# A change to a kernel

A Trainium2 kernel in Tile for eight cores. Each change is traced through the code before it is run; then its result is given, and at the end why.

## The inputs

From the reference program:

~~~python
kernel_name = 'mk_xattn_ffn_d1_seqx_r4_dd53a2'
~~~

The reference program's inputs, by name, type and shape, before any split over the cores:

~~~text
x: bfloat16 [16, 100, 256]
ctx_1024: bfloat16 [16, 361, 256]
L0_xattn_q_w: bfloat16 [256, 256]
L0_xattn_q_b: bfloat16 [256]
L0_xattn_k_w: bfloat16 [256, 256]
L0_xattn_k_b: bfloat16 [256]
L0_xattn_v_w: bfloat16 [256, 256]
L0_xattn_v_b: bfloat16 [256]
L0_xattn_o_w: bfloat16 [256, 256]
L0_xattn_o_b: bfloat16 [256]
L0_ffn_router_w: bfloat16 [8, 256]
L0_ffn_gate_w: bfloat16 [8, 1024, 256]
L0_ffn_up_w: bfloat16 [8, 1024, 256]
L0_ffn_down_w: bfloat16 [8, 256, 1024]
~~~

## The kernel

This version passes the check below. Lines that stand in the diff are not repeated here, as marked.

~~~python
import ml_dtypes
import numpy as np
from concourse import mybir
import concourse.bass as bass
G = ("core_a", "core_b", "hbm")
AF = mybir.ActivationFunctionType
ALU = mybir.AluOpType
AX = mybir.AxisListType
BF = mybir.dt.bfloat16
F32 = mybir.dt.float32
C = 80
KT = C // 16
NS = 8 * C
SPLIT = [(lo, min(lo + 512, NS)) for lo in range(0, NS, 512)]
GROUPS = [list(range(8))]
def input_shard_spec():
    return {
        "x": (G, None, None),
        "ctx_1024": (G, None, None),
        "L0_ffn_gate_w": (G, None, None),
# ... lines 21 to 28 stand in the diff
    p = np.arange(128)
    c[:, FOLD : FOLD + 128] = (p[:, None] // 32 == p[None, :] // 32) & (p[:, None] % 16 == p[None, :] % 16)
    freqs = 1.0 / 10000.0 ** (np.arange(8, dtype=np.float64) / 8)
    d = p % 16
    ang = np.arange(100)[None, :] * freqs[d % 8][:, None]
    sgn = np.where(d < 8, -1.0, 1.0)[:, None]
    tab = np.where((p % 32 < 16)[:, None], np.cos(ang), sgn * np.sin(ang))
    c[:, TABK : TABK + 100] = tab
    c[:, TABQ : TABQ + 100] = 0.25 * tab
    q = np.arange(100)
    diff = q[:, None] - q[None, :]
    c[:100, MASK : MASK + 100] = np.where((diff >= 0) & (diff <= 64), 0.0, -1e30)
    c[:100, TRI : TRI + 100] = q[:, None] < q[None, :]
    c[:, IOTA : IOTA + C] = np.arange(C)[None, :] - 256.0
    for h in range(8):
        for r in range(32):
            dd = r if r < 16 else (r - 16 + 8) % 16
            c[h * 16 + dd, PERM + h * 32 + r] = 1.0
    return c.astype(ml_dtypes.bfloat16)
def kernel(tc, ins, outs):
    from contextlib import ExitStack
    nc = tc.nc
# ... lines 51 to 76 stand in the diff
        nc.sync.dma_start_transpose(out=gT[:], in_=ins["L0_ffn_gate_w"][0])
# ... lines 78 to 95 stand in the diff
            def sm():
                return psB.tile([128, 512], F32, name="sm", tag="sm")
            def smb():
# ... lines 99 to 104 stand in the diff
            xn = T([100, 2, 256], BF, "xn")
            for b in range(2):
                nc.vector.bn_stats(out=st1[:, b], in_=xb[:, b])
            for b in range(2):
# ... lines 109 to 241 stand in the diff
            )
# ... lines 243 to 330 stand in the diff
            cc.wait_inc(cc.sems[0], inc, acquire=[xe[:]])
        PT = T([128, KT, 2, 100], BF, "PT")
        with tc.psum_pool(name="psP", bufs=1) as psP:
            pp = psP.tile([128, KT, 2, 100], BF, name="pp")
            for k in range(KT):
# ... lines 336 to 341 stand in the diff
        nc.vector.tensor_scalar_max(cn[:], sw[:, 1:2], 1.0)
        nc.vector.reciprocal(out=cn[:], in_=cn[:])
        mw = T([128, 1], F32, "mw")
        nc.vector.tensor_mul(mw[:], sw[:, 0:1], cn[:])
        hT = T([128, 8, NS], BF, "hT")
        eo = T([128, KT, 256], BF, "eo")
        with tc.psum_pool(name="psF", bufs=3) as psF, tc.sbuf_pool(name="sg", bufs=3) as sgp:
            for i in range(8):
                ps = []
                for w in (gT, uT):
                    t = psF.tile([128, NS], F32, name="gu", tag="gu")
                    for c in range(2):
                        for lo, hi in SPLIT:
                            k0, k1 = lo // 128, hi // 128
                            nc.tensor.matmul(t[:, lo:hi], w[:, c, i * 128 : i * 128 + 128], xe[:, :, c * C + 16 * k0 : c * C + 16 * k1].rearrange("p e (k s) -> p k e s", s=16), start=(c == 0), stop=(c == 1))
                    ps.append(t)
                sg = sgp.tile([128, NS], BF, name="sg")
                nc.scalar.activation(out=sg[:], in_=ps[0][:], func=AF.Silu)
                nc.vector.tensor_tensor(out=hT[:, i], in0=sg[:], in1=ps[1][:], op=ALU.mult)
            for k in range(KT):
                t = psF.tile([128, 256], F32, name="dn", tag="gu")
                for i in range(8):
                    nc.tensor.matmul(t[:], hT[:, i, 128 * k : 128 * k + 128], dT[:, i], start=(i == 0), stop=(i == 7))
                if k % 2:
                    nc.vector.tensor_scalar_mul(eo[:, k], t[:], mw[:])
                else:
                    nc.scalar.mul(eo[:, k], t[:], mw[:])
        ret = T([128, KT, 256], BF, "ret")
        with tc.collective(replica_groups=GROUPS, shared_outs=[ret[:]], sems=1) as cc:
            inc = cc.remote_dma_broadcast_einops(ret[:], eo[:], remote_sem=cc.sems[0], rearrange="R (S k) j f -> S (R k) j f")
            cc.wait_inc(cc.sems[0], inc, acquire=[ret[:]])
        fin = T([100, 2, 256], BF, "fin")
        for h in range(2):
            for k in range(KT):
                nc.tensor.matmul(x2[0:100, h], PT[:, k, h], ret[:, k], start=False, stop=(k == KT - 1), skip_group_check=True)
            (nc.scalar.copy if h == 0 else nc.vector.tensor_copy)(fin[:, h], x2[0:100, h])
        allo = T([100, 2, 8, 256], BF, "allo")
        with tc.collective(replica_groups=GROUPS, shared_outs=[allo[:]], sems=1) as cc:
            inc = cc.remote_dma_broadcast_einops(allo[:], fin[:], remote_sem=cc.sems[0], repeat="R p h f -> S p h R f")
            cc.wait_inc(cc.sems[0], inc, acquire=[allo[:]])
        out = outs[0][:, :, :].flatten().rearrange("(h p f) -> p h f", h=2, p=100)
        nc.sync.dma_start(out=out, in_=allo[:].rearrange("p h s f -> p h (s f)"))
~~~

## The check

Each version is built for the chip and then run in the instruction-level simulator with its race detector on. The run must end, and the outputs must be finite and agree with the reference within bounds. A version can fail by a data race, a semaphore race, a deadlock, NaN or inf, wrong values, a read of memory that it has not written, or a refusal by the build. The simulator fills memory that was never written with NaN and refuses most reads of bytes that still belong to an earlier tile. Tile gives a tile its slot at its first write; tiles of one tag take their slots in the order in which the code first writes them, while other ready work may be reordered; a deadlock over slots is found when the kernel is built.

## Change 1, to the kernel above

~~~diff
--- before.py
+++ after.py
@@ -21,8 +21,8 @@
         "L0_ffn_up_w": (G, None, None),
         "L0_ffn_down_w": (G, None, None),
     }
-IDENT, FOLD, TABQ, TABK, MASK, TRI, IOTA, PERM = 0, 128, 256, 356, 456, 556, 656, 736
-NCONST = PERM + 256
+IDENT, PERM, FOLD, TABQ, TABK, MASK, TRI, IOTA = 0, 128, 384, 512, 612, 712, 812, 912
+CUT1, CUT2, NCONST = FOLD, MASK, IOTA + C
 def _consts():
     c = np.zeros((128, NCONST), np.float32)
     c[:, IDENT : IDENT + 128] = np.eye(128)
@@ -51,26 +51,31 @@
     x_in, ctx_in = ins["x"], ins["ctx_1024"]
     cdram = nc.inline_tensor(_consts(), name="consts_tab")
     with ExitStack() as es:
+        es.enter_context(tc.manual_schedule())
         pool = es.enter_context(tc.sbuf_pool(name="sbuf", bufs=1))
         def T(shape, dt, name):
             return pool.tile(shape, dt, name=name)
         xb = T([100, 2, 256], BF, "xb")
+        cb = T([100, 2, 256], BF, "cb")
+        cst = T([128, CUT1], BF, "cst")
+        cst2 = T([128, CUT2 - CUT1], BF, "cst2")
+        cst3 = T([128, NCONST - CUT2], BF, "cst3")
+        wn = {k: T([128, 2, 256], BF, "wn" + k) for k in "qkvo"}
+        brow = T([1, 4, 256], BF, "brow")
+        rwn = T([8, 256], BF, "rwn")
+        def load_w(k, eng):
+            eng.dma_start(out=wn[k][:], in_=ins[f"L0_xattn_{k}_w"].rearrange("(c p) d -> p c d", p=128))
         nc.sync.dma_start(out=xb[:], in_=x_in.rearrange("b s d -> s b d"))
-        cst = T([128, NCONST], BF, "cst")
-        nc.scalar.dma_start(out=cst[:], in_=cdram[:, :])
-        cb = T([100, 2, 256], BF, "cb")
-        nc.sync.dma_start(out=cb[:], in_=ctx_in[:, 0:100, :].rearrange("b s d -> s b d"))
-        wn = {}
-        for k, eng in (("k", nc.scalar), ("q", nc.sync), ("v", nc.sync), ("o", nc.sync)):
-            wn[k] = T([128, 2, 256], BF, "wn" + k)
-            eng.dma_start(out=wn[k][:], in_=ins[f"L0_xattn_{k}_w"].rearrange("(c p) d -> p c d", p=128))
-        brow = T([1, 4, 256], BF, "brow")
-        for i, k in enumerate("qkvo"):
+        nc.scalar.dma_start(out=cst[:], in_=cdram[:, 0:CUT1])
+        load_w("k", nc.sync)
+        nc.scalar.dma_start(out=cb[:], in_=ctx_in[:, 0:100, :].rearrange("b s d -> s b d"))
+        load_w("q", nc.sync)
+        nc.sync.dma_start(out=cst2[:], in_=cdram[:, CUT1:CUT2])
+        load_w("v", nc.sync)
+        nc.sync.dma_start(out=cst3[:], in_=cdram[:, CUT2:NCONST])
+        load_w("o", nc.sync)
+        for i, k in ((1, "k"), (0, "q"), (2, "v")):
             nc.gpsimd.dma_start(out=brow[:, i, :], in_=ins[f"L0_xattn_{k}_b"][:].unsqueeze(0))
-        rwn = T([8, 256], BF, "rwn")
-        nc.gpsimd.dma_start(out=rwn[:], in_=ins["L0_ffn_router_w"][:, :])
-        obc = T([8, 256], BF, "obc")
-        nc.gpsimd.dma_start(out=obc[:], in_=ins["L0_xattn_o_b"][:].unsqueeze(0).broadcast_to([8, 256]))
         gT = T([128, 2, 1024], BF, "gT")
         uT = T([128, 2, 1024], BF, "uT")
         dT = T([128, 8, 256], BF, "dT")
@@ -78,18 +83,34 @@
         nc.sync.dma_start_transpose(out=uT[:], in_=ins["L0_ffn_up_w"][0])
         nc.sync.dma_start_transpose(out=dT[:], in_=ins["L0_ffn_down_w"][0])
         ident = cst[:, IDENT : IDENT + 128]
-        fold = cst[:, FOLD : FOLD + 128]
         perm = cst[:, PERM : PERM + 256]
+        fold = cst2[:, 0:128]
+        tabs = {"q": cst2[:, TABQ - CUT1 : TABQ - CUT1 + 100], "k": cst2[:, TABK - CUT1 : TABK - CUT1 + 100]}
+        mask = cst3[0:100, 0:100]
+        tri = cst3[0:100, TRI - CUT2 : TRI - CUT2 + 100]
+        iota = cst3[0:100, IOTA - CUT2 : IOTA - CUT2 + C]
+        junk = T([128, 512], BF, "junk")
+        nc.vector.memset(junk[:], 0.0)
         ones = T([128, 200], BF, "ones")
         nc.vector.memset(ones[:], 1.0)
-        onesf = T([8, 100], F32, "onesf")
-        nc.vector.memset(onesf[:], 1.0)
         mhalf = T([128, 2], F32, "mhalf")
-        nc.gpsimd.memset(mhalf[:], -0.5)
+        nc.vector.memset(mhalf[:], -0.5)
+        onesF = T([100, 128], F32, "onesF")
+        nc.vector.memset(onesF[:], 1.0)
         vaug = T([100, 2, 16, 17], BF, "vaug")
-        nc.gpsimd.memset(vaug[:], 1.0)
+        nc.vector.memset(vaug[:], 1.0)
+        def table(func):
+            nc.scalar.preload_act_table(func)
+        table(AF.Exp)
         pay1 = T([128, 8, 25, 4], BF, "pay1")
-        xres = None
+        cat = T([128, 8, 25, 4], BF, "cat")
+        RA = T([128, 272], BF, "RA")
+        RB = T([128, 272], BF, "RB")
+        XA = T([128, 144], BF, "XA")
+        XB = T([128, 144], BF, "XB")
+        BR = T([1, 272], BF, "BR")
+        w2v = (RA[:, 0:16], RB[:, 256:272])
+        rwv = (XA[:, 0:16], XB[:, 128:144])
         with tc.psum_pool(name="psA", bufs=3) as psA, tc.psum_pool(name="psB", bufs=2) as psB:
             def big():
                 return psA.tile([128, 2, 512], F32, name="big", tag="big")
@@ -99,6 +120,18 @@
                 return psB.tile([128, 1024], BF, name="smb", tag="sm")
             def tr(out, in_, n):
                 nc.tensor.transpose(out, in_, ident[0:n, 0:n])
+            def warm(n, t):
+                for _ in range(n):
+                    nc.tensor.matmul(t, junk[:, 0:128], junk[:], start=True, stop=True)
+            wps = sm()
+            warm(8, wps[:])
+            bp = T([1, 2, 16, 32], BF, "bp")
+            bsrc = brow[:, 0:2, :].rearrange("p k (h d) -> p k h d", h=16)
+            for i in (1, 0):
+                nc.gpsimd.tensor_copy(bp[:, i, :, 0:16], bsrc[:, i])
+                nc.gpsimd.tensor_copy(bp[:, i, :, 16:24], bsrc[:, i, :, 8:16])
+                nc.gpsimd.tensor_copy(bp[:, i, :, 24:32], bsrc[:, i, :, 0:8])
+            bpf = bp[:].rearrange("p k h r -> p k (h r)")
             st1 = T([100, 2, 6], F32, "st1")
             mv1 = T([100, 2, 2], F32, "mv1")
             rs1 = T([100, 2], F32, "rs1")
@@ -109,133 +142,170 @@
                 nc.vector.bn_aggr(out=mv1[:, b], in_=st1[:, b])
             nc.vector.tensor_scalar_add(rs1[:], mv1[:, :, 1], 1e-5)
             nc.gpsimd.tensor_tensor(out=rs1[:], in0=rs1[:], in1=mhalf[0:100, :], op=ALU.pow)
-            for b in range(2):
-                nc.vector.tensor_scalar(out=xn[:, b], in0=xb[:, b], scalar1=mv1[:, b, 0:1], scalar2=rs1[:, b : b + 1], op0=ALU.subtract, op1=ALU.mult)
-            wT = {}
-            for k in "kq":
-                wT[k] = T([128, 2, 512], BF, "wT" + k)
+            wT = {k: T([128, 2, 512 if k in "kq" else 256], BF, "wT" + k) for k in "kqv"}
+            def permute_w(k):
                 ps = big()
                 for c in range(2):
                     for oc in range(2):
                         nc.tensor.matmul(ps[:, c, oc * 256 : oc * 256 + 256], wn[k][:, oc, c * 128 : c * 128 + 128], perm, start=True, stop=True)
-                nc.scalar.copy(out=wT[k][:], in_=ps[:])
-            for k in "vo":
-                wT[k] = T([128, 2, 256], BF, "wT" + k)
-                ps = smb()
-                for c in range(2):
-                    for oc in range(2):
-                        tr(ps[:, c * 256 + oc * 128 : c * 256 + oc * 128 + 128], wn[k][:, oc, c * 128 : c * 128 + 128], 128)
-                nc.vector.tensor_copy(wT[k][:], ps[:, 0:512].rearrange("p (c o) -> p c o", c=2))
-            bp = T([1, 2, 16, 32], BF, "bp")
-            bsrc = brow[:, 0:2, :].rearrange("p k (h d) -> p k h d", h=16)
-            nc.gpsimd.tensor_copy(bp[:, :, :, 0:16], bsrc)
-            nc.gpsimd.tensor_copy(bp[:, :, :, 16:24], bsrc[:, :, :, 8:16])
-            nc.gpsimd.tensor_copy(bp[:, :, :, 24:32], bsrc[:, :, :, 0:8])
-            bpf = bp[:].rearrange("p k h r -> p k (h r)")
-            def transpose_tokens(src, name):
+                return ps
+            def transpose_tokens(src):
                 ps = smb()
                 pv = ps[:, 0:400].rearrange("p (c t) -> p c t", c=2)
                 for c in range(2):
                     for b in range(2):
                         tr(pv[:, c, b * 100 : b * 100 + 100], src[:, b, c * 128 : c * 128 + 128], 100)
                 return pv
+            def transpose_w(k):
+                ps = smb()
+                for c in range(2):
+                    for oc in range(2):
+                        tr(ps[:, c * 256 + oc * 128 : c * 256 + oc * 128 + 128], wn[k][:, oc, c * 128 : c * 128 + 128], 128)
+                return ps[:, 0:512].rearrange("p (c o) -> p c o", c=2)
+            pay = lambda c: pay1[:].rearrange("p S j c -> p c j S")[:, c]
+            ps = permute_w("k")
+            nc.scalar.copy(out=wT["k"][:, 0], in_=ps[:, 0])
+            nc.vector.tensor_copy(wT["k"][:, 1], ps[:, 1])
             ctxT = T([128, 2, 200], BF, "ctxT")
-            nc.vector.tensor_copy(ctxT[:], transpose_tokens(cb, "c"))
-            xnT = T([128, 2, 200], BF, "xnT")
-            nc.vector.tensor_copy(xnT[:], transpose_tokens(xn, "x"))
-            for_pay = lambda lo: pay1[:].rearrange("p S j c -> p c j S")[:, lo : lo + 2]
-            nc.vector.tensor_copy(for_pay(2), transpose_tokens(xb, "r").rearrange("p c (j S) -> p c j S", S=8))
-            def proj(k, i, src, tab):
+            nc.scalar.copy(out=ctxT[:], in_=transpose_tokens(cb))
+            ps = permute_w("q")
+            nc.scalar.copy(out=wT["q"][:], in_=ps[:])
+            for b in range(2):
+                nc.vector.tensor_scalar(out=xn[:, b], in0=xb[:, b], scalar1=mv1[:, b, 0:1], scalar2=rs1[:, b : b + 1], op0=ALU.subtract, op1=ALU.mult)
+            def proj(k, i, src):
                 ps = big()
                 for g in range(4):
                     o = ps[:, g // 2, (g % 2) * 200 : (g % 2) * 200 + 200]
                     for c in range(2):
                         nc.tensor.matmul(o, wT[k][:, c, g * 128 : g * 128 + 128], src[:, c, :], start=(c == 0), stop=False)
                     nc.tensor.matmul(o, bpf[:, i, g * 128 : g * 128 + 128], ones[0:1, 0:200], start=False, stop=True)
-                out = T([128, 2, 400], BF, "rot" + k)
-                nc.vector.tensor_tensor(
-                    out=out[:].rearrange("p t (a s) -> p t a s", a=4),
-                    in0=ps[:, :, 0:400].rearrange("p t (a s) -> p t a s", a=4),
-                    in1=cst[:, tab : tab + 100].unsqueeze(1).unsqueeze(1).broadcast_to([128, 2, 4, 100]),
-                    op=ALU.mult,
-                )
-                return out
-            kt = proj("k", 1, ctxT, TABK)
+                return ps
+            def rope(k, ps, out):
+                for t in range(2):
+                    nc.vector.tensor_tensor(
+                        out=out[:, t].rearrange("p (a s) -> p a s", a=4),
+                        in0=ps[:, t, 0:400].rearrange("p (a s) -> p a s", a=4),
+                        in1=tabs[k].unsqueeze(1).broadcast_to([128, 4, 100]),
+                        op=ALU.mult,
+                    )
+            psk = proj("k", 1, ctxT)
+            xnT = T([128, 2, 200], BF, "xnT")
+            nc.vector.tensor_copy(xnT[:], transpose_tokens(xn))
+            kt = T([128, 2, 400], BF, "kt")
+            rope("k", psk, kt)
+            psq = proj("q", 0, xnT)
             psk = big()
+            kd = T([128, 2, 400], BF, "kd")
             for t in range(2):
                 nc.tensor.matmul(psk[:, t, 0:400], fold, kt[:, t, :], start=True, stop=True)
-            kd = T([128, 2, 400], BF, "kd")
-            nc.scalar.copy(out=kd[:], in_=psk[:, :, 0:400])
-            qt = proj("q", 0, xnT, TABQ)
+                nc.scalar.copy(out=kd[:, t], in_=psk[:, t, 0:400])
+            qt = T([128, 2, 400], BF, "qt")
+            rope("q", psq, qt)
+            mask4 = mask.unsqueeze(1).broadcast_to([100, 4, 100])
+            nm = T([100, 4, 8], BF, "nm")
+            prob = T([100, 4, 8, 100], BF, "prob")
+            probT = T([100, 4, 8, 100], BF, "probT")
+            rs = T([100, 2, 16], F32, "rs")
+            ctxn = T([100, 2, 256], BF, "ctxn")
+            SS, avs = {}, {}
+            def scores(it):
+                b, jp = it // 2, it % 2
+                S = SS[it] = big()
+                for jj in range(2):
+                    nc.tensor.matmul(S[0:100, jj, 0:400], ident[0:100, 0:100], mask4, start=True, stop=False, skip_group_check=True)
+                for g in range(4):
+                    for jj in range(2):
+                        r = 32 * (2 * jp + jj)
+                        o = (g % 2) * 200 + b * 100
+                        nc.tensor.matmul(S[0:100, jj, g * 100 : g * 100 + 100], qt[r : r + 32, g // 2, o : o + 100], kd[r : r + 32, g // 2, o : o + 100], start=False, stop=False, skip_group_check=True)
+                nc.vector.tensor_reduce(out=nm[:, it].rearrange("p (j g) -> p j g", j=2), in_=S[0:100, :, 0:400].rearrange("p j (g k) -> p j g k", g=4), axis=AX.X, op=ALU.max, negate=True)
+            def expo(it):
+                S = SS[it]
+                for jj in range(2):
+                    nc.tensor.matmul(S[0:100, jj, 0:400], ident[0:100, 0:100], nm[:, it, 4 * jj : 4 * jj + 4].unsqueeze(2).broadcast_to([100, 4, 100]), start=False, stop=True, skip_group_check=True)
+                nc.scalar.activation(out=prob[:, it].rearrange("p (j g) k -> p j (g k)", j=2), in_=S[0:100, :, 0:400], func=AF.Exp)
+            def transp(it):
+                pT = smb()
+                for hh in range(8):
+                    tr(pT[0:100, hh * 100 : hh * 100 + 100], prob[:, it, hh], 100)
+                pv = pT[0:100, 0:800].rearrange("p (h q) -> p h q", h=8)
+                nc.scalar.copy(out=probT[:, it, 0:4], in_=pv[:, 0:4])
+                nc.vector.tensor_copy(probT[:, it, 4:8], pv[:, 4:8])
+            def av(b):
+                t = sm()
+                for jp in range(2):
+                    for hh in range(8):
+                        h = (hh % 4) * 4 + 2 * jp + hh // 4
+                        nc.tensor.matmul(t[0:100, h * 17 : h * 17 + 17], probT[:, 2 * b + jp, hh], vaug[:, b, h, :], start=True, stop=True)
+                avv = t[0:100, 0:272].rearrange("p (h d) -> p h d", h=16)
+                nc.vector.reciprocal(out=rs[:, b], in_=avv[:, :, 16])
+                nc.vector.tensor_tensor(out=ctxn[:, b].rearrange("p (h d) -> p h d", h=16), in0=avv[:, :, 0:16], in1=rs[:, b].unsqueeze(2).broadcast_to([100, 16, 16]), op=ALU.mult)
+            scores(0)
+            scores(1)
+            nc.scalar.copy(out=wT["v"][:], in_=transpose_w("v"))
+            expo(0)
             for b in range(2):
                 ps = sm()
                 for c in range(2):
                     nc.tensor.matmul(ps[0:100, 0:256], ctxT[:, c, b * 100 : b * 100 + 100], wT["v"][:, c, :], start=(c == 0), stop=False)
                 nc.tensor.matmul(ps[0:100, 0:256], ones[0:1, 0:100], brow[:, 2, :], start=False, stop=True)
                 nc.scalar.copy(out=vaug[:, b, :, 0:16], in_=ps[0:100, 0:256].rearrange("p (h d) -> p h d", h=16))
-            mask4 = cst[0:100, MASK : MASK + 100].unsqueeze(1).broadcast_to([100, 4, 100])
-            nm = T([100, 2, 2, 8], F32, "nm")
-            prob = T([100, 2, 2, 8, 100], BF, "prob")
-            probT = T([100, 2, 2, 8, 100], BF, "probT")
-            rs = T([100, 2, 16], F32, "rs")
-            ctxn = T([100, 2, 256], BF, "ctxn")
-            for b in range(2):
-                avs = []
-                for jp in range(2):
-                    S = big()
-                    for jj in range(2):
-                        nc.tensor.matmul(S[0:100, jj, 0:400], ident[0:100, 0:100], mask4, start=True, stop=False, skip_group_check=True)
-                    for g in range(4):
-                        for jj in range(2):
-                            r = 32 * (2 * jp + jj)
-                            o = (g % 2) * 200 + b * 100
-                            nc.tensor.matmul(S[0:100, jj, g * 100 : g * 100 + 100], qt[r : r + 32, g // 2, o : o + 100], kd[r : r + 32, g // 2, o : o + 100], start=False, stop=(g == 3), skip_group_check=True)
-                    sv = S[0:100, :, 0:400].rearrange("p j (g k) -> p j g k", g=4)
-                    nc.vector.tensor_reduce(out=nm[:, b, jp].rearrange("p (j g) -> p j g", j=2), in_=sv, axis=AX.X, op=ALU.max, negate=True)
-                    for hh in range(8):
-                        nc.scalar.activation(out=prob[:, b, jp, hh], in_=sv[:, hh // 4, hh % 4, :], func=AF.Exp, bias=nm[:, b, jp, hh : hh + 1])
-                    pT = smb()
-                    for hh in range(8):
-                        tr(pT[0:100, hh * 100 : hh * 100 + 100], prob[:, b, jp, hh], 100)
-                    nc.vector.tensor_copy(probT[:, b, jp], pT[0:100, 0:800].rearrange("p (h q) -> p h q", h=8))
-                av = sm()
-                for h in range(16):
-                    g, j = h // 4, h % 4
-                    nc.tensor.matmul(av[0:100, h * 17 : h * 17 + 17], probT[:, b, j // 2, (j % 2) * 4 + g], vaug[:, b, h, :], start=True, stop=True)
-                avv = av[0:100, 0:272].rearrange("p (h d) -> p h d", h=16)
-                nc.vector.reciprocal(out=rs[:, b], in_=avv[:, :, 16])
-                nc.vector.tensor_tensor(out=ctxn[:, b].rearrange("p (h d) -> p h d", h=16), in0=avv[:, :, 0:16], in1=rs[:, b].unsqueeze(2).broadcast_to([100, 16, 16]), op=ALU.mult)
-            nc.vector.tensor_copy(for_pay(0), transpose_tokens(ctxn, "a").rearrange("p c (j S) -> p c j S", S=8))
+            scores(2)
+            expo(1)
+            transp(0)
+            scores(3)
+            transp(1)
+            expo(2)
+            av(0)
+            transp(2)
+            expo(3)
+            transp(3)
+            av(1)
+            table(AF.Silu)
+            pv = transpose_tokens(ctxn).rearrange("p c (j S) -> p c j S", S=8)
+            nc.vector.tensor_copy(pay(0), pv[:, 0])
+            nc.scalar.copy(out=pay(1), in_=pv[:, 1])
+            nc.gpsimd.dma_start(out=rwn[:], in_=ins["L0_ffn_router_w"][:, :])
+            nc.gpsimd.dma_start(out=brow[:, 3, :], in_=ins["L0_xattn_o_b"][:].unsqueeze(0))
+            pv = transpose_tokens(xb).rearrange("p c (j S) -> p c j S", S=8)
+            nc.scalar.copy(out=pay(2), in_=pv[:, 0])
+            nc.vector.tensor_copy(pay(3), pv[:, 1])
+            pv = transpose_w("o")
+            nc.scalar.copy(out=RA[:, 16:272], in_=pv[:, 0])
+            nc.vector.tensor_copy(RB[:, 0:256], pv[:, 1])
+            nc.gpsimd.tensor_copy(XA[:, 16:144], ident)
+            nc.gpsimd.tensor_copy(XB[:, 0:128], ident)
             rsum = T([8, 1], F32, "rsum")
+            rwc = T([8, 256], F32, "rwc")
+            rhl = T([8, 2, 256], BF, "rhl")
             nc.vector.tensor_reduce(out=rsum[:], in_=rwn[:], axis=AX.X, op=ALU.add)
-            nc.vector.tensor_scalar_mul(rsum[:], rsum[:], 1.0 / 256.0)
-            rwc = T([8, 256], F32, "rwc")
-            nc.vector.tensor_scalar(out=rwc[:], in0=rwn[:], scalar1=rsum[:], scalar2=None, op0=ALU.subtract)
-            rhl = T([8, 2, 256], BF, "rhl")
-            nc.vector.tensor_copy(rhl[:, 0], rwc[:])
-            nc.vector.tensor_tensor(out=rhl[:, 1], in0=rwc[:], in1=rhl[:, 0], op=ALU.subtract)
-            obp = T([8, 256], F32, "obp")
-            nc.vector.tensor_mul(obp[:], rwc[:], obc[:])
-            obs = T([8, 1], F32, "obs")
-            nc.vector.tensor_reduce(out=obs[:], in_=obp[:], axis=AX.X, op=ALU.add)
-            obd = T([8, 8], F32, "obd")
-            nc.vector.tensor_scalar(out=obd[:], in0=ident[0:8, 0:8], scalar1=obs[:], scalar2=None, op0=ALU.mult)
+            nc.gpsimd.tensor_scalar_mul(rsum[:], rsum[:], 1.0 / 256.0)
+            nc.gpsimd.tensor_scalar(out=rwc[:], in0=rwn[:], scalar1=rsum[:], scalar2=None, op0=ALU.subtract)
+            nc.gpsimd.tensor_copy(rhl[:, 0], rwc[:])
+            nc.gpsimd.tensor_tensor(out=rhl[:, 1], in0=rwc[:], in1=rhl[:, 0], op=ALU.subtract)
+            nc.gpsimd.tensor_copy(BR[:, 16:272], brow[:, 3, :])
             ps = smb()
             for c in range(2):
                 for hl in range(2):
                     o = (c * 2 + hl) * 8
                     tr(ps[:, o : o + 8], rhl[:, hl, c * 128 : c * 128 + 128], 8)
-            rwT = T([128, 2, 2, 8], BF, "rwT")
-            nc.vector.tensor_copy(rwT[:].rearrange("p c l e -> p (c l e)"), ps[:, 0:32])
+            for c in range(2):
+                nc.vector.tensor_copy(rwv[c], ps[:, 16 * c : 16 * c + 16])
             ps = sm()
             for ic in range(2):
                 for n, (oc, hl) in enumerate(((0, 0), (1, 0), (0, 1), (1, 1))):
-                    nc.tensor.matmul(ps[:, ic * 8 : ic * 8 + 8], wn["o"][:, oc, ic * 128 : ic * 128 + 128], rwT[:, oc, hl], start=(n == 0), stop=(n == 3))
-            w2 = T([128, 2, 2, 8], BF, "w2")
-            psv = ps[:, 0:16].rearrange("p (c e) -> p c e", c=2)
-            nc.vector.tensor_copy(w2[:, :, 0], psv)
-            nc.vector.tensor_tensor(out=w2[:, :, 1], in0=psv, in1=w2[:, :, 0], op=ALU.subtract)
-        cat = T([128, 8, 25, 4], BF, "cat")
+                    nc.tensor.matmul(ps[:, ic * 8 : ic * 8 + 8], wn["o"][:, oc, ic * 128 : ic * 128 + 128], rwv[oc][:, hl * 8 : hl * 8 + 8], start=(n == 0), stop=(n == 3))
+            for c in range(2):
+                nc.tensor.matmul(ps[:, 16 + c : 17 + c], brow[:, 3, c * 128 : c * 128 + 128], ones[0:1, 0:1], start=True, stop=True)
+            for c in range(2):
+                nc.vector.tensor_copy(w2v[c][:, 0:8], ps[:, 8 * c : 8 * c + 8])
+                nc.vector.tensor_tensor(out=w2v[c][:, 8:16], in0=ps[:, 8 * c : 8 * c + 8], in1=w2v[c][:, 0:8], op=ALU.subtract)
+            obT = T([128, 2], BF, "obT")
+            nc.vector.tensor_copy(obT[:], ps[:, 16:18])
+            for n, (c, hl) in enumerate(((0, 0), (1, 0), (0, 1), (1, 1))):
+                nc.tensor.matmul(ps[0:1, 32:40], obT[:, c : c + 1], rwv[c][:, hl * 8 : hl * 8 + 8], start=(n == 0), stop=(n == 3))
+            nc.vector.tensor_copy(BR[:, 0:8], ps[0:1, 32:40])
+            nc.vector.tensor_tensor(out=BR[:, 8:16], in0=ps[0:1, 32:40], in1=BR[:, 0:8], op=ALU.subtract)
         with tc.collective(replica_groups=GROUPS, shared_outs=[cat[:]], sems=1) as cc:
             inc = cc.remote_dma_broadcast_einops(
                 cat[:].rearrange("p R j c -> p R (j c)"), pay1[:].rearrange("p S j c -> p S (j c)"), remote_sem=cc.sems[0], rearrange="R p S f -> S p R f"
@@ -243,88 +313,91 @@
             cc.wait_inc(cc.sems[0], inc, acquire=[cat[:]])
         es2 = es.enter_context(ExitStack())
         psX = es2.enter_context(tc.psum_pool(name="psX", bufs=1))
-        x2 = psX.tile([128, 2, 512], F32, name="x2")[:, :, 0:256]
+        xl = psX.tile([128, 2, 512], F32, name="xl")
+        x2 = xl[:, :, 16:272]
         with tc.psum_pool(name="psR", bufs=1) as psR:
-            rt = psR.tile([128, 2, 2, 8], F32, name="rt")
-            lg, pos = rt[:, 0], rt[:, 1]
+            def warm(n, t):
+                for _ in range(n):
+                    nc.tensor.matmul(t, junk[:, 0:128], junk[:], start=True, stop=True)
+            wps = psR.tile([128, 512], F32, name="wps")
+            warm(8, wps[:])
+            pos = psR.tile([128, 2, 8], F32, name="pos")
+            stp = psR.tile([128, 16], F32, name="stp")
             for h in range(2):
                 lhs = [cat[:].rearrange("p R j c -> p (R j) c")[:, 100 * h : 100 * h + 100, c] for c in range(4)]
-                n = 0
-                seq = [(lhs[c], w2[:, c, 0]) for c in range(2)] + [(lhs[2 + c], rwT[:, c, 0]) for c in range(2)]
-                seq += [(lhs[c], w2[:, c, 1]) for c in range(2)] + [(lhs[2 + c], rwT[:, c, 1]) for c in range(2)]
-                for n, (l, r) in enumerate(seq):
-                    nc.tensor.matmul(lg[0:100, h], l, r, start=(n == 0), stop=False)
-                nc.tensor.matmul(lg[0:100, h], onesf[:], obd[:], start=False, stop=True)
-            for h in range(2):
-                lhs = [cat[:].rearrange("p R j c -> p (R j) c")[:, 100 * h : 100 * h + 100, c] for c in range(4)]
-                for c in range(2):
-                    nc.tensor.matmul(x2[0:100, h], lhs[c], wT["o"][:, c], start=(c == 0), stop=False, skip_group_check=True)
-                for c in range(2):
-                    nc.tensor.matmul(x2[0:100, h, c * 128 : c * 128 + 128], lhs[2 + c], ident, start=False, stop=False, skip_group_check=True)
-                nc.tensor.matmul(x2[0:100, h], ones[0:1, 0:100], brow[:, 3, :], start=False, stop=True, skip_group_check=True)
+                o = xl[0:100, h]
+                nc.tensor.matmul(o[:, 0:288], junk[:, 0:100], junk[:, 0:288], start=True, stop=False, skip_group_check=True)
+                nc.tensor.matmul(o[:, 0:272], ones[0:1, 0:100], BR[:], start=False, stop=False, skip_group_check=True)
+                nc.tensor.matmul(o[:, 0:272], lhs[0], RA[:], start=False, stop=False, skip_group_check=True)
+                nc.tensor.matmul(o[:, 16:288], lhs[1], RB[:], start=False, stop=False, skip_group_check=True)
+                nc.tensor.matmul(o[:, 0:144], lhs[2], XA[:], start=False, stop=False, skip_group_check=True)
+                nc.tensor.matmul(o[:, 144:288], lhs[3], XB[:], start=False, stop=True, skip_group_check=True)
             lgs = T([100, 2, 8], F32, "lgs")
-            nc.vector.tensor_copy(lgs[:], lg[0:100])
             m8 = T([100, 2, 8], F32, "m8")
+            lsum = T([100, 2, 2, 8], F32, "lsum")
+            for h in range(2):
+                lv = xl[0:100, h, 0:288]
+                nc.vector.tensor_reduce(out=lsum[:, h, 0], in_=lv[:, 0:16].rearrange("p (l e) -> p e l", l=2), axis=AX.X, op=ALU.add)
+                nc.vector.tensor_reduce(out=lsum[:, h, 1], in_=lv[:, 272:288].rearrange("p (l e) -> p e l", l=2), axis=AX.X, op=ALU.add)
+            nc.vector.tensor_tensor(out=lgs[:], in0=lsum[:, :, 0], in1=lsum[:, :, 1], op=ALU.add)
             for h in range(2):
                 nc.vector.max(out=m8[:, h], in_=lgs[:, h])
             sel = T([100, 2, 2, 8], BF, "sel")
             top1 = T([100, 2, 8], BF, "top1")
             nc.vector.tensor_tensor(out=sel[:, :, 1], in0=lgs[:], in1=m8[:, :, 1:2].broadcast_to([100, 2, 8]), op=ALU.is_ge)
-            nc.vector.tensor_tensor(out=top1[:], in0=lgs[:], in1=m8[:, :, 0:1].broadcast_to([100, 2, 8]), op=ALU.is_ge)
-            tri = cst[0:100, TRI : TRI + 100]
             nc.tensor.matmul(pos[0:100], tri, sel[:, :, 1], start=True, stop=False, skip_group_check=True)
             nc.tensor.matmul(pos[0:100, 1], ones[0:100, 0:100], sel[:, 0, 1], start=False, stop=True, skip_group_check=True)
+            st2 = T([100, 2, 6], F32, "st2")
+            mv2 = T([100, 2, 2], F32, "mv2")
+            rs2 = T([100, 2], F32, "rs2")
+            nmr = T([100, 2], F32, "nmr")
+            for h in range(2):
+                nc.vector.bn_stats(out=st2[:, h], in_=x2[0:100, h])
+            for h in range(2):
+                nc.vector.bn_aggr(out=mv2[:, h], in_=st2[:, h])
             posb = T([100, 2, 8], BF, "posb")
+            nc.vector.tensor_scalar_add(rs2[:], mv2[:, :, 1], 1e-5)
+            nc.gpsimd.tensor_tensor(out=rs2[:], in0=rs2[:], in1=mhalf[0:100, :], op=ALU.pow)
             nc.vector.scalar_tensor_tensor(out=posb[:], in0=sel[:, :, 1], scalar=-256.0, in1=pos[0:100], op0=ALU.mult, op1=ALU.add)
+            dl = T([100, 2], F32, "dl")
+            nc.vector.tensor_tensor(out=dl[:], in0=m8[:, :, 0], in1=m8[:, :, 1], op=ALU.subtract)
+            nc.vector.tensor_tensor(out=top1[:], in0=lgs[:], in1=m8[:, :, 0:1].broadcast_to([100, 2, 8]), op=ALU.is_ge)
             P = T([100, 2, KT, 8, 16], BF, "P")
             for h in range(2):
                 nc.vector.tensor_tensor(
                     out=P[:, h],
-                    in0=cst[0:100, IOTA : IOTA + C].rearrange("p (k s) -> p k s", k=KT).unsqueeze(2).broadcast_to([100, KT, 8, 16]),
+                    in0=iota.rearrange("p (k s) -> p k s", k=KT).unsqueeze(2).broadcast_to([100, KT, 8, 16]),
                     in1=posb[:, h].unsqueeze(1).unsqueeze(3).broadcast_to([100, KT, 8, 16]),
                     op=ALU.is_equal,
                 )
-            st2 = T([100, 2, 6], F32, "st2")
-            mv2 = T([100, 2, 2], F32, "mv2")
-            rs2 = T([100, 2], F32, "rs2")
-            for h in range(2):
-                nc.vector.bn_stats(out=st2[:, h], in_=x2[0:100, h])
-            for h in range(2):
-                nc.vector.bn_aggr(out=mv2[:, h], in_=st2[:, h])
-            nc.vector.tensor_scalar_add(rs2[:], mv2[:, :, 1], 1e-5)
-            nc.gpsimd.tensor_tensor(out=rs2[:], in0=rs2[:], in1=mhalf[0:100, :], op=ALU.pow)
             xn2 = T([100, 2, 256], BF, "xn2")
-            for h in range(2):
-                nc.vector.tensor_scalar(out=xn2[:, h], in0=x2[0:100, h], scalar1=mv2[:, h, 0:1], scalar2=rs2[:, h : h + 1], op0=ALU.subtract, op1=ALU.mult)
-            dl = T([100, 2], F32, "dl")
-            nc.vector.tensor_tensor(out=dl[:], in0=m8[:, :, 0], in1=m8[:, :, 1], op=ALU.subtract)
-            nc.vector.tensor_mul(dl[:], dl[:], rs2[:])
+            nc.gpsimd.scalar_tensor_tensor(out=nmr[:], in0=mv2[:, :, 0], scalar=-1.0, in1=rs2[:], op0=ALU.mult, op1=ALU.mult)
+            for h in range(2):
+                nc.scalar.activation(out=xn2[:, h], in_=x2[0:100, h], func=AF.Identity, scale=rs2[:, h : h + 1], bias=nmr[:, h : h + 1])
+            nc.gpsimd.tensor_tensor(out=dl[:], in0=dl[:], in1=rs2[:], op=ALU.mult)
             th = T([100, 2], F32, "th")
             nc.scalar.activation(out=th[:], in_=dl[:], func=AF.Tanh, scale=0.5)
             wb = T([100, 2], F32, "wb")
             nc.gpsimd.tensor_scalar(out=wb[:], in0=th[:], scalar1=-0.5, scalar2=0.5, op0=ALU.mult, op1=ALU.add)
             wt = T([100, 2, 8], F32, "wt")
             wt2 = T([100, 2, 8], F32, "wt2")
+            wsum = T([100, 2, 2, 8], F32, "wsum")
+            nc.gpsimd.tensor_copy(wsum[:, :, 1], sel[:, :, 1])
             nc.gpsimd.tensor_tensor(out=wt[:], in0=sel[:, :, 1], in1=wb[:].unsqueeze(2).broadcast_to([100, 2, 8]), op=ALU.mult)
             nc.gpsimd.tensor_tensor(out=wt2[:], in0=top1[:], in1=th[:].unsqueeze(2).broadcast_to([100, 2, 8]), op=ALU.mult)
-            wsum = T([100, 2, 2, 8], F32, "wsum")
             nc.gpsimd.tensor_tensor(out=wsum[:, :, 0], in0=wt[:], in1=wt2[:], op=ALU.add)
-            nc.gpsimd.tensor_copy(wsum[:, :, 1], sel[:, :, 1])
-            stp = psR.tile([128, 16], F32, name="stp")
-            onesF = T([100, 128], F32, "onesF")
-            nc.gpsimd.memset(onesF[:], 1.0)
-            for h in range(2):
-                nc.tensor.matmul(stp[:], onesF[:], wsum[:, h].rearrange("p k e -> p (k e)"), start=(h == 0), stop=(h == 1))
+            warm(6, wps[:])
             pay2 = T([128, 8, 2 * C + 4], BF, "pay2")
-            nc.vector.tensor_copy(pay2[:, :, 2 * C :].bitcast(F32), stp[:].rearrange("p (k e) -> p e k", k=2))
             for c in range(2):
-                cp = psR.tile([128, NS], F32, name=f"cp{c}")
+                cp = psR.tile([128, NS], F32, name="cp")
                 for lo, hi in SPLIT:
                     for h in range(2):
                         nc.tensor.matmul(cp[:, lo:hi], xn2[:, h, c * 128 : c * 128 + 128], P[:, h].rearrange("p k e s -> p (k e s)")[:, lo:hi], start=(h == 0), stop=(h == 1))
-                (nc.scalar.copy if c == 0 else nc.vector.tensor_copy)(
-                    pay2[:, :, c * C : c * C + C].rearrange("p e (k s) -> p k e s", k=KT), cp[:].rearrange("p (k e s) -> p k e s", k=KT, e=8)
-                )
+                dst = pay2[:, :, c * C : c * C + C].rearrange("p e (k s) -> p k e s", k=KT)
+                (nc.scalar.copy if c == 0 else nc.vector.tensor_copy)(dst, cp[:].rearrange("p (k e s) -> p k e s", k=KT, e=8))
+            for h in range(2):
+                nc.tensor.matmul(stp[:], onesF[:], wsum[:, h].rearrange("p k e -> p (k e)"), start=(h == 0), stop=(h == 1))
+            nc.vector.tensor_copy(pay2[:, :, 2 * C :].bitcast(F32), stp[:].rearrange("p (k e) -> p e k", k=2))
         xe = T([128, 8, 2 * C + 4], BF, "xe")
         with tc.collective(replica_groups=GROUPS, shared_outs=[xe[:]], sems=1) as cc:
             inc = cc.remote_dma_broadcast_einops(xe[:], pay2[:], remote_sem=cc.sems[0], rearrange="R p S f -> S p R f")
@@ -336,6 +409,9 @@
                 for h in range(2):
                     nc.tensor.transpose(pp[:, k, h], P[:, h, k].rearrange("p e s -> p (e s)"), ident[0:100, 0:100])
             nc.vector.tensor_copy(PT[:], pp[:])
+            wps = psP.tile([128, 512], F32, name="wps2")
+            for _ in range(8):
+                nc.tensor.matmul(wps[:], junk[:, 0:128], junk[:], start=True, stop=True)
         sw = T([128, 2], F32, "sw")
         nc.vector.tensor_reduce(out=sw[:], in_=xe[:, :, 2 * C :].bitcast(F32).rearrange("p r k -> p k r"), axis=AX.X, op=ALU.add)
         cn = T([128, 1], F32, "cn")
~~~

### Trace

1. Hunks in order.
- Constants reordered: `IDENT, PERM, FOLD, TABQ, TABK, MASK, TRI, IOTA` = 0, 128, 384, 512, 612, 712, 812, 912; `CUT1`=384, `CUT2`=712, `NCONST`=992.
- `tc.manual_schedule()`; the table becomes `cst`, `cst2`, `cst3`; loads move between queues; `obc` goes; `brow` row 3 and `rwn` load late.
- New `junk`, RA/RB/XA/XB/BR, early `cat` and `onesF`, act table preloads, and memsets on VectorE.
- Attention split into `scores/expo/transp/av` with the max applied through PE; `nm` is BF.
- Router weights folded into the RA..BR operands.
- `xl` (2 banks) holds logits and x2; `psR` gets `wps`, `pos`, `stp`, `cp`.
- `xn2` on ScalarE, small work on GpSimd, `stp` matmuls after `cp`.
- `wps2` warm matmuls in `psP`.

2. Constant slices. `cst` has columns 0..383: ident 0:128, perm 128:384. `cst2` is 328 wide: fold 0:128, TABQ 128:228, TABK 228:328, exact. `cst3` is 280 wide: mask 0:100, tri 100:200, iota 200:280, exact. `_consts` writes by the same names, and PERM's last column is 128+7*32+31=383. No slice overruns.

3. Removed names. `obc`, `onesf`, `obd`, `w2`, `rwT`, `lg`, `wT["o"]`: does a later line still use one? The printed tail uses `x2`, `P`, `PT`, `ident`, `xe`; none of the removed names appears. `brow[:, 3, :]` is loaded before `BR[:, 16:272]` and before the `ps[:, 16 + c : 17 + c]` matmuls. The bias prep reads only rows 0 and 1, the v bias row 2; all three are loaded at the top.

4. Slots of `big` (3 slots of 2 banks) with each engine in written order. Tiles: 1 permute k, 2 permute q, 3 proj k, 4 proj q, 5 fold, 6..9 S0..S3. Tile 4 needs 1, read by two copies written earlier. Tile 5 needs 2, copied to `wT["q"]` earlier. S0 needs 3, read by `rope("k", psk, kt)` earlier. S1 needs 4, read by `rope("q", psq, qt)` before `scores(0)`. S2 needs 5, read by the `kd` copies. S3 needs S0, whose last reader is `expo(0)`, before `scores(3)`. No cycle.

5. Slots of `sm` (2 banks): wps, cb, xn, v weight, v b0, v b1, pT0, pT1, av0, pT2, pT3, av1, ctxn, xb, o, rhl, last ps. Does any stay live across two later ones? Each but `wps`, which nothing reads, is evacuated within its own block before the next first write.

6. Cross-engine order. PE's `expo(0)` needs `nm` from VectorE, whose queue then holds: reduce 0, reduce 1, reduce 2, `probT` 0 half, reduce 3. Reduce 2 waits for `scores(2)` on PE, written after `expo(0)`; ScalarE's exp 0 waits only for PE. `transp(0)` needs exp 0. `av(0)` needs `probT` 0 and 1 and `vaug`, all written earlier. GpSimd's `bp` copies wait only for loads, then `pow` waits for `rs1`. No loop of waits.

7. PSUM accumulation in S. Mask matmul starts bank jj, q·k adds, VectorE reads mid-group, then `nm[:, it, 4 * jj : 4 * jj + 4]` broadcast adds with start=False. Is a mid-group read allowed? The Trainium skill's PSUM page says a synchronised read of a partial sum inside a group is allowed, and VectorE reads do not touch the bits. In column block g the k bytes receive -max of j=jj, head g, matching the reduce's "(j g)" order. Masked entries stay near -1e30, exp 0. `nm` in bf16 shifts a row by a small common amount; the column of ones in `vaug` sums the same probabilities, so the shift divides out.
   Row tiles: with jp=0, bank 0 gets r=0 and bank 1 gets r=32, so no two 32-row tiles meet in one bank within that S tile.

8. Head indices in `av`: jp=0, hh=0 gives h=0; hh=5 gives h=(1)*4+0+1=5, j=1, g=1; jp=1, hh=7 gives h=12+2+1=15. Each h appears once, and `probT[:, 2 * b + jp, hh]` matches.

9. Shared PSUM reads. `probT` halves, `pay(0)`/`pay(1)` and RA/RB are read from one bank by ScalarE and VectorE. Would they collide? Both readers use the same tile, and Tile orders any two engines on one bank of a tensor. `wT["k"]` halves lie in two banks.

10. Last `ps`: groups at columns 0:8, 8:16, 16, 17 each finish before the next start, so clearing bits loses nothing. Columns 32:40 need `obT`, the last VectorE read of that bank before them, so PE waits. The rows are [0:1], and `obT[:, c : c + 1]` by 8 columns gives [1,8]. Correct.

11. The `xl` columns. `o[:, 0:288]` with zeros and start=True sets bits on all 288. BR: logit bias hi/lo 0:16, o bias 16:272. RA: w2 c=0 at 0:16, Wo c=0 at 16:272. RB at 16:288: Wo c=1 at 16:272, w2 c=1 at 272:288. XA at 0:144: router c=0, identity on 16:144. XB at 144:288: identity on 144:272, router c=1 at 272:288. `x2` is 16:272, and `lsum` adds both l halves of both ends. Every part of RA..BR is written before the collective: halves by copies, `rwv`, `w2v`, ident copies, BR 0:8, 8:16, 16:272. Nothing unwritten.
   `rwv[c]` takes transposes at 16c (hi) and 16c+8 (lo), as `o = (c * 2 + hl) * 8` places them.

12. Pool `psR`: wps 1, pos 1, stp 1, cp 2560 B = 2 banks, plus xl 2: 7 of 8. The second `cp` waits for ScalarE's copy of the first, which needs nothing later. `psP`: 2 + 2. `psF`: 6 + 2 = 8. The warm matmuls with start=True sit in their own banks, so xl's bits survive to the final `start=False` matmuls.

13. Norm and weights. `nmr` = -mean*rs2, and Identity gives rs2*x - mean*rs2; scale and bias are [100,1] F32. The GpSimd `scalar_tensor_tensor` and `tensor_tensor` operands `mv2`, `rs2`, `dl`, `sel`, `th` are all SBUF, so the PSUM ban is kept. `posb` reads `pos` in PSUM but on VectorE with one PSUM input. `wsum` halves are both written before the `stp` matmuls; `onesF` is set at the top. `pay2[:, :, 2 * C :]` is filled before the send.

14. Transposing DMAs are all on sync, written before the first remote broadcast; Tile serializes transposes against remote sends. `cat` declared early is only written by the collective, with `acquire=[cat[:]]` before readers. SBUF growth is under 1 KiB, since the removed tiles free nearly what the new ones take.

15. Weighing. No fault was found. What remains is builder acceptance of `preload_act_table`, the bf16 max output, and the GpSimd form, on which the Trainium skill does not say. The riskiest new access is the unioned accumulation in `xl`; the covering start matmul `o[:, 0:288]` closes it. The forecast is that the version passes.

Verdict before the run: it passes the check (chance of passing: 80 in 100).

### Result

The version was refused by the build.

~~~text
ValueError: I-547: Engine Pool is invalid for TensorScalarPtr instruction. Must be DVE. A scalar_tensor_tensor runs only on the Vector engine (DVE), and the compiler refuses the program. Use nc.vector.scalar_tensor_tensor
~~~

## Trying a fix

The build refuses an instruction that it calls TensorScalarPtr on engine Pool, and the message adds that a scalar_tensor_tensor runs only on the Vector engine. The change adds one such call on GpSimd: `nc.gpsimd.scalar_tensor_tensor(out=nmr[:], in0=mv2[:, :, 0], scalar=-1.0, in1=rs2[:], op0=ALU.mult, op1=ALU.mult)`, which forms -mean*rs2 as the bias of the Identity activation. Step 13 checked only that its operands lie in SBUF, and step 15 left the GpSimd form open. The other printed scalar_tensor_tensor, for `posb`, is already on `nc.vector`. The remaining GpSimd arithmetic uses `tensor_tensor`, `tensor_scalar`, `tensor_scalar_mul` and `tensor_copy`. A repair has to form the same product on VectorE before the two activations; its inputs `mv2` and `rs2` are both written earlier, so the call can stay in place.

~~~diff
--- before.py
+++ after.py
@@ -372,5 +372,5 @@
                 )
             xn2 = T([100, 2, 256], BF, "xn2")
-            nc.gpsimd.scalar_tensor_tensor(out=nmr[:], in0=mv2[:, :, 0], scalar=-1.0, in1=rs2[:], op0=ALU.mult, op1=ALU.mult)
+            nc.vector.scalar_tensor_tensor(out=nmr[:], in0=mv2[:, :, 0], scalar=-1.0, in1=rs2[:], op0=ALU.mult, op1=ALU.mult)
             for h in range(2):
                 nc.scalar.activation(out=xn2[:, h], in_=x2[0:100, h], func=AF.Identity, scale=rs2[:, h : h + 1], bias=nmr[:, h : h + 1])
~~~

The patched call runs on the engine that the message names, with the same operands and result. VectorE then waits for the GpSimd `pow` that writes `rs2`, which itself waits only for the earlier `tensor_scalar_add` on VectorE, so no loop of waits arises. No tile or byte is added. The risk is a second fault that the refusal hid, such as the manual order, the preloads, or numerical bounds with bf16 `nm`. Chance of passing: 77 in 100.

The patched version passed the check.

The run confirms that the named instruction was the whole refusal and that nothing it hid fails the check; the patched version was not run on a chip. The patch cures the fault. The `nmr` product now stands in VectorE's queue behind the `P` compares.

"A repair has to form the same product on VectorE" is too strong: GpSimd's `tensor_tensor` and `tensor_scalar` pass here. "Checked only" omits step 13's algebra of `nmr`. Besides the `tensor_scalar_add`, `pow` reads `mhalf`.

## Why change 1 failed

The deciding rule comes from the message: it binds the instruction to an engine, and shapes, dtypes and operand memory do not enter. Before the change nothing needed this product. The old `xn2` was formed on VectorE by a `tensor_scalar` that subtracts the mean and multiplies by `rs2`; moving it to ScalarE's `scale` and `bias` form brought in the negated scaled mean.

On a chip. The build refuses this version, so no program exists and nothing reaches a chip.

The trace in hindsight. Step 13 missed the fault. It reached the line and wrote of "the GpSimd `scalar_tensor_tensor` and `tensor_tensor` operands" that they are all SBUF, "so the PSUM ban is kept". That tested where the operands live and left open whether the engine has the instruction. Step 15 then listed "the GpSimd form" among the things left to the builder, but its forecast that the version passes was false; the verdict gave 80.

The printed code held a warning: the `posb` line, which the change leaves as it was, issues the same instruction on `nc.vector`, and no line shown of the kernel that passed issues it on `nc.gpsimd`. That gives ground for doubt; the message gives the rule. The patched version passed with this one line moved, so the change's other printed lines needed no repair for the check.

To carry over. When a change moves work to GpSimd, check for each call that the engine accepts that instruction at all, besides checking that its operands are in SBUF. A `scalar_tensor_tensor` belongs on the Vector engine.
